# A change to a kernel

A Trainium2 kernel in raw Bass. Each change is traced through the code before it is run; then its result is given, and at the end why.

## The inputs

From the reference program:

~~~python
kernel_name = 'mk_lm_tower_d1_tok_ids768_r4_3e7bb3'
~~~

The reference program's inputs, by name, type and shape:

~~~text
x: int32 [64, 128]
fside_BSS_adj_cooc: float32 [64, 128, 128]
itok_BS_1_30519: int32 [64, 128]
fside_BSS_adj_het: float32 [64, 128, 128]
itok_BS_0_30521: int32 [64, 128]
fside_BSS_adj_isg: float32 [64, 128, 128]
itok_BS_1_30520: int32 [64, 128]
L0_tok_word_emb: float32 [30522, 192]
L0_tok_pos_emb: float32 [128, 192]
L0_tok_W_cooc: float32 [16, 192]
L0_tok_b_cooc: float32 [16]
L0_tok_W_het: float32 [16, 192]
L0_tok_b_het: float32 [16]
L0_tok_W_isg: float32 [16, 192]
L0_tok_b_isg: float32 [16]
L0_tok_W_proj: float32 [192, 240]
L0_tok_b_proj: float32 [192]
L0_tok_ln_gamma: float32 [192]
L0_tok_ln_beta: float32 [192]
L0_attn_w1: float32 [16, 3]
L0_attn_b1: float32 [16]
L0_attn_w2: float32 [16, 16]
L0_attn_b2: float32 [16]
L0_attn_w3: float32 [192, 16]
L0_attn_b3: float32 [192]
L0_attn_freq: float32 [16]
L0_attn_deltas_abs: float32 [192]
L0_attn_bias: float32 [192]
L0_ffn_Wr: float32 [8, 192]
L0_ffn_Wi: float32 [8, 768, 192]
L0_ffn_bi: float32 [8, 768]
L0_ffn_Wo: float32 [8, 192, 768]
L0_ffn_bo: float32 [8, 192]
~~~

## The kernel

This version passes the check below. Parts that the changes do not touch are left out, as marked.

~~~python
from contextlib import ExitStack
import concourse.bass as bass
from concourse import mybir
B, S, D = 64, 128, 192
V = 30522
GRAPHS, GD = 3, 16
E, F = 8, 768
D0 = 128
D1 = D - D0
PG = D1 + GRAPHS * GD
Q = 4
NQ = B // Q
FC = F // 128
WI, WO = 2 * F, FC * D
WE = WI + WO
UP, DOWN = WI + FC, WO + D
BLOB = UP + DOWN
XROW = 2 * D + 4
TS = 256
NT = (2 * B * S + E * (TS - 1)) // TS
NC = NT * TS // 128
CC = 8
NCH = D // CC
RING = 4
KG = GRAPHS * Q
QG = 4
GRP = QG * Q
NG = NQ // QG
W3 = 3
ROUNDS = -(-NT // W3)
PICKS = 8
NFFT = 2 * S
EPS_TOK, EPS_LN = 1e-12, 1e-5
TWO_PI = 6.283185307179586
# ... lines 35 to 37 left out
MAGIC = 12582912.0
SPARE = TS
def tower(nc, t, out):
    fp32, bf16, i32, u32 = mybir.dt.float32, mybir.dt.bfloat16, mybir.dt.int32, mybir.dt.uint32
    ALU, ACT, AX = mybir.AluOpType, mybir.ActivationFunctionType, mybir.AxisListType
    ctx = ExitStack()
    with ctx:
        def sb(name, shape, dt=fp32):
            return ctx.enter_context(nc.sbuf_tensor(name, shape, dt))
        def sem(name):
            return ctx.enter_context(nc.semaphore(name))
        def repeat(ap, at, n):
            dims = [list(d) for d in ap.ap]
            dims.insert(at, [0, n])
            return bass.AP(tensor=ap.tensor, offset=ap.offset, ap=dims)
        def reverse(ap):
            dims = [list(d) for d in ap.ap]
            step, n = dims[-1]
            dims[-1] = [-step, n]
            return bass.AP(tensor=ap.tensor, offset=ap.offset + step * (n - 1), ap=dims)
        def after(eng, semaphore, value):
            if not isinstance(value, int) or value > 0:
                eng.wait_ge(semaphore, value)
        def steps(eng, n, body, first=1, last=0):
            for it in range(first):
                body(it)
            with eng.Fori(first, n - last) as it:
                body(it)
            for it in range(n - last, n):
                body(it)
        out_rows = out[0:B * S, :].rearrange("(b s) d -> b s d", s=S)
        kpad_d = nc.dram_tensor("kpad_d", (D, NFFT), fp32).ap()
        xtab_d = nc.dram_tensor("xtab_d", (B * S, XROW // 2), fp32).ap()
        blob_d = nc.dram_tensor("blob_d", (E, 128, BLOB), fp32).ap()
        def parts(room):
            up_w, down_w = room[:, 0:UP], room[:, UP:BLOB]
            return (up_w[:, 0:WI // 2].bitcast(bf16), up_w[:, WI // 2:WI].bitcast(bf16), up_w[:, WI:UP],
                    down_w[:, 0:WO // 2].bitcast(bf16), down_w[:, WO // 2:WO].bitcast(bf16), down_w[:, WO:DOWN])
        ident = sb("ident", [128, 128])
        identb = sb("identb", [128, 128], bf16)
        tri = sb("tri", [128, 128], bf16)
        ones_b = sb("ones_b", [128, 128], bf16)
        zero_f = sb("zero_f", [128, 2, D])
        iota_f = sb("iota_f", [128, 256])
        cst = sb("cst", [128, 128 + 128 + 256 + 128 + 1 + NC + 2 * B])
        mean_w = sb("mean_w", [128, Q])
        cs = sb("cs", [128, 2, KG])
        ids_i = sb("ids_i", [128, 1 + GRAPHS, B], i32)
        wp0 = sb("wp0", [128, D])
        wp1 = sb("wp1", [PG, D])
        posb = sb("posb", [128, D])
        scale_shift = sb("scale_shift", [128, 2 * D])
        gamma, beta = scale_shift[:, 0:D], scale_shift[:, D:2 * D]
        wg = sb("wg", [128, 2, GRAPHS, GRAPHS * GD])
        gbias = sb("gbias", [128, 1])
        wr = sb("wr", [128, 3 * E])
        wr0, wr1 = wr[:, 0:E], wr[:, E:3 * E]
        junk = sb("junk", [128, 1])
        filt = sb("filt", [128, 2, 4])
        net = sb("net", [16, 16 + D + 3 + 16 + S])
        w2T, w3T, net_cols = net[:, 0:16], net[:, 16:16 + D], net[:, 16 + D:19 + D]
        w1T, net_z = net[0:3, 19 + D:35 + D], net[0:3, 35 + D:35 + D + S]
        kT = sb("kT", [128, 2, NFFT])
        emb_g = sb("emb_g", [128, 2, Q, D])
        ev_g = sb("ev_g", [128, 2, GRAPHS, Q, D])
        adj_s = sb("adj_s", [128, 2, GRAPHS, Q, 128])
        gt_s = sb("gt_s", [128, 2, KG])
        xt0 = sb("xt0", [128, 2, Q * 128])
        xt1 = sb("xt1", [128, 2, Q * 128])
        ys = sb("ys", [128, 2, Q, D])
        start = ys[:, :, :, :].rearrange("p a b d -> p (a b d)")
        pos, bproj = start[:, 0:D], start[:, D:2 * D]
        posT0, posT1 = start[:, 2 * D:2 * D + 128], start[0:D1, 2 * D + 128:2 * D + 256]
        dec = start[:, 2 * D + 256:2 * D + 512].rearrange("p (c t) -> p c t", c=2)
        sinb = start[0:16, 2 * D + 512:2 * D + 1152].rearrange("p (n t) -> p n t", n=5)
        stats = sb("stats", [128, GRP, 6])
        mv = sb("mv", [128, GRP, 2])
        rs = sb("rs", [128, 3, GRP])
        ln1 = sb("ln1", [128, Q])
        ln2 = sb("ln2", [128, 2, 2, Q])
        ln3 = sb("ln3", [128, 2, B])
        Hs = sb("Hs", [128, B, D])
        U_room = sb("U", [128, max(D * B, B * XROW // 2)])
        U = U_room[:, 0:D * B]
        Ut = U.rearrange("p (c b) -> p c b", b=B)
        wst = sb("wst", [128, WE])
        blob = sb("blob", [128, BLOB])
        xrow_f = U_room[:, 0:B * XROW // 2].rearrange("p (b x) -> p b x", b=B)
        xrow = U_room[:, 0:B * XROW // 2].bitcast(bf16).rearrange("p (b x) -> p b x", b=B)
        old_adj = adj_s[:, :, :, :, :].rearrange("p a j q h -> p (a j q h)")
        xn1 = old_adj[:, 3 * Q * 128:4 * Q * 128].rearrange("p (a n) -> p a n", a=2)
        xnT0 = old_adj[:, 0:2 * Q * 128].rearrange("p (a n) -> p a n", a=2)
        xnT1 = old_adj[:, 2 * Q * 128:3 * Q * 128].rearrange("p (a n) -> p a n", a=2)
        top = sb("top", [128, 2, Q, E])
        topi = sb("topi", [128, GRP, E], u32)
        wsm = sb("wsm", [128, 4, B])
        e01 = sb("e01", [128, 2, B])
        rt = ev_g[:, :, :, :, :].rearrange("p a g q d -> p (a g q d)")
        toep = rt[:, 0:RING * CC * 128].rearrange("p (a c t) -> p a c t", a=RING, c=CC)
        at = [0]
        def carve(n):
            at[0] += n
            assert at[0] <= 2 * GRAPHS * Q * D
            return rt[:, at[0] - n:at[0]]
        xn = carve(2 * Q * D).rearrange("p (a q d) -> p a q d", a=2, q=Q)
# ... lines 143 to 169 left out
        def carve_h(n):
            at_h[0] += n
            assert at_h[0] <= D * B
            return flat[:, at_h[0] - n:at_h[0]]
# ... lines 174 to 183 left out
        bank = [ctx.enter_context(nc.psum_tensor(f"bank{i}", [128, 512], fp32)) for i in range(8)]
# ... lines 185 to 205 left out
        gvec = sem("gvec")
        gt_ready = sem("gt_ready")
        gfeat = sem("gfeat")
        gfeat_ready = sem("gfeat_ready")
# ... lines 210 to 227 left out
        xn_t = sem("xn_t")
        xn1_ready = sem("xn1_ready")
        xnT_ready = sem("xnT_ready")
        logits = sem("logits")
        gap_ready = sem("gap_ready")
        exp_done = sem("exp_done")
        wts_done = sem("wts_done")
        hot_ready = sem("hot_ready")
        ranks = sem("ranks")
        eid_done = sem("eid_done")
        hot_1_ready = sem("hot_1_ready")
        hot_p_ready = sem("hot_p_ready")
        hot_q_ready = sem("hot_q_ready")
        pick_used = sem("pick_used")
        table = sem("table")
        ids_done = sem("ids_done")
        wi_in = [sem(f"wi_in{w}") for w in range(W3)]
        wo_in = [sem(f"wo_in{w}") for w in range(W3)]
        stage_done = sem("stage_done")
        xg_in = [sem(f"xg_in{w}") for w in range(W3)]
        xg_t = sem("xg_t")
        xgT_ready = sem("xgT_ready")
        up = sem("up")
        gelu = sem("gelu")
        hid = sem("hid")
        down = sem("down")
        biased = sem("biased")
        yo_ready = sem("yo_ready")
        scat = [sem(f"scat{h}") for h in range(2)]
        block = ctx.enter_context(nc.Block())
        N_LOADS = 16
        def store_expert(eng, e):
            eng.wait_ge(w_lo, e + 1)
            eng.dma_start(blob_d[bass.ds(e, 1), :, :].rearrange("e p x -> p (e x)"), blob[:, :]).then_inc(w_out, 16)
        @block.sync
        def _(sp):
            n = [0]
            def load(dst, src):
                n[0] += 1
                sp.dma_start(dst, src).then_inc(loaded, 16)
            sp.dma_start(ids_i[:, :, :], t["ids"].rearrange("p (j b) -> p j b", j=1 + GRAPHS)).then_inc(ids_in, 16)
            load(cst[:, :], t["cst"])
            load(wp0[:, :], t["WpT"][0:D0, :])
            load(wp1[:, :], t["WpT"][D0:D0 + PG, :])
            load(pos[:, :], t["pos"])
            load(bproj[:, :], t["b_proj"].partition_broadcast(128))
            load(scale_shift[:, :], t["gamma_beta"].partition_broadcast(128))
            for c, rows in ((0, D0), (1, D1)):
                own = bass.AP(tensor=wg, offset=c * GRAPHS * GRAPHS * GD,
                              ap=[[2 * GRAPHS * GRAPHS * GD, rows], [(GRAPHS + 1) * GD, GRAPHS], [1, GD]])
                load(own, t["WgT"][c * D0:c * D0 + rows, :].rearrange("d (j g) -> d j g", j=GRAPHS))
            load(gbias[D1:PG, :], t["gbias"])
            load(wr0, t["WrT"][0:D0, :])
            for h in range(2):
                load(wr1[h * D1:(h + 1) * D1, h * E:(h + 1) * E], t["WrT"][D0:D, :])
            load(filt[:, 0, 0:3], t["filt"][0:D0, :])
            load(filt[0:D1, 1, 0:3], t["filt"][D0:D, :])
            load(net[:, 0:19 + D], t["net"])
            load(net[0:3, 19 + D:35 + D + S], t["net_in"])
            assert n[0] == N_LOADS, n[0]
            def load_adj(i, p):
                for j in range(GRAPHS):
                    sp.dma_start(adj_s[:, p, j, :, :].rearrange("p r h -> p (r h)"),
                                 t["adj"][j][bass.ds(i * Q, Q), :, :].rearrange("b (c r) h -> (b c) (r h)", r=Q)).then_inc(adj_in[p], 16)
            def load_expert(e):
                sp.dma_start(wst[:, :], t["wsrc"][bass.ds(e, 1), :, :].rearrange("e p x -> p (e x)")).then_inc(w_in, 16)
                bi, bo = parts(blob)[2], parts(blob)[5]
                sp.dma_start(bi, t["bi"][bass.ds(e, 1), :, :].rearrange("e p x -> p (e x)")).then_inc(w_in, 16)
                sp.dma_start(bo,
                              t["bo"][bass.ds(e, 1), :, :].rearrange("e o x -> o (e x)").to_broadcast([128, D])).then_inc(w_in, 16)
            load_adj(0, 0)
            load_adj(1, 1)
            load_expert(0)
            with sp.Fori(0, NQ // 2 - 1) as it:
                for p in range(2):
                    sp.wait_ge(colsum, 2 * it + p + 1)
                    load_adj(2 * it + p + 2, p)
                sp.wait_ge(w_out, 16 * (it + 1))
                sp.sem_inc(sp_turn, 1)
                load_expert(it + 1)
            sp.wait_ge(kready, 2)
            sp.dma_start(kpad_d[0:D0, :], kT[:, 0, :]).then_inc(kpad_stored, 16)
            sp.dma_start(kpad_d[D0:D, :], kT[0:D1, 1, :]).then_inc(kpad_stored, 16)
            sp.wait_ge(kpad_stored, 32)
            def load_toep(c, s):
                src = bass.AP(tensor=kpad_d.tensor, offset=c * (CC * NFFT), ap=[[1, 128], [NFFT, CC], [1, 128]])
                sp.dma_start(toep[:, s, :, :], src).then_inc(toep_in[s], 16)
            sp.wait_ge(gvec, NQ)
            for s in range(RING):
                load_toep(s, s)
            store_expert(sp, E - 1)
            with sp.Fori(1, NCH // RING) as it:
                for s in range(RING):
                    sp.wait_ge(turned, it * RING + s + 1 - RING)
                    load_toep(it * RING + s, s)
            def store_rows(g):
                sp.dma_start(out_rows[bass.ds(g * GRP, GRP), :, :].rearrange("b s d -> s b d"),
                             Hs[:, bass.ds(g * GRP, GRP), :]).then_inc(h_out, 16)
                sp.wait_ge(wts_done, g + 1)
                sp.sem_inc(sp_turn, 1)
                sp.wait_ge(lo_done, QG * (g + 1))
                sp.sem_inc(sp_turn, 1)
                sp.dma_start(xtab_d[bass.ds(g * (GRP * S), GRP * S), :].rearrange("(b s) x -> s b x", s=S),
                             xrow_f[:, bass.ds(g * GRP, GRP), :]).then_inc(xrow_out, 16)
# ... lines 332 to 340 left out
            def expert(q):
                return sp.value_load(eid[0:1, bass.ds(q, 1)], min_val=0, max_val=E - 1)
            def load_up(e, w):
                sp.dma_start(wbuf[w][:, 0:UP], blob_d[bass.ds(e, 1), :, 0:UP].rearrange("e p x -> p (e x)")).then_inc(wi_in[w], 16)
            def load_down(e, w):
                sp.dma_start(wbuf[w][:, UP:BLOB], blob_d[bass.ds(e, 1), :, UP:BLOB].rearrange("e p x -> p (e x)")).then_inc(wo_in[w], 16)
# ... lines 347 to 374 left out
        def _(pool):
            def gathers(i):
                p = i % 2
                after(pool, emb_t, i - 1)
                for b in range(Q):
                    pool.indirect_dma_start(emb_g[:, p, b, :], None, t["word_emb"],
                                            bass.IndirectOffsetOnAxis(ap=ids_i[:, 0, i * Q + b:i * Q + b + 1], axis=0)).then_inc(emb_in[p], 16)
                after(pool, gvec, i - 1)
                for j in range(GRAPHS):
                    for b in range(Q):
                        pool.indirect_dma_start(ev_g[:, p, j, b, :], None, t["word_emb"],
                                                bass.IndirectOffsetOnAxis(ap=ids_i[:, 1 + j, i * Q + b:i * Q + b + 1], axis=0)).then_inc(ev_in[p], 16)
            pool.wait_ge(ids_in, 16)
            for i in range(NQ):
                gathers(i)
            def low(i, p):
                pool.wait_ge(ln_done, i + 1)
                after(pool, xn_t, i - 1)
                pool.sem_inc(pool_turn, 1)
                nc.gpsimd.tensor_copy(xn1[:, p, :].rearrange("p (b d) -> p b d", b=Q), xn[:, p, :, D0:D]).then_inc(xn1_ready, 1)
                pool.wait_ge(hi_done, i + 1)
                b = bass.ds(i * Q, Q)
                nc.gpsimd.tensor_tensor(xrow[:, b, D:D + D1], xn[:, p, :, D0:D], xrow[:, b, D0:D], ALU.subtract)
                nc.gpsimd.tensor_tensor(xrow[:, b, D + D1:2 * D], xn[:, p, :, 0:D0], xrow[:, b, 0:D0], ALU.subtract).then_inc(lo_done, 1)
            def lows(it):
                for p in range(2):
                    low(2 * it + p, p)
            steps(pool, NQ // 2, lows)
            def fetch(q, w):
                pool.wait_ge(stage_done, q + 1)
                pool.sem_inc(pool_turn, 1)
                for h in range(2):
                    pool.indirect_dma_start(xg_f[:, w, h, :], None, xtab_d,
                                            bass.IndirectOffsetOnAxis(ap=gi[:, w, h:h + 1], axis=0)).then_inc(xg_in[w], 16)
            def add_rows(q, p):
                for h in range(2):
                    after(pool, scat[h], 16 * q)
                pool.wait_ge(yo_ready, q + 1)
                pool.sem_inc(pool_turn, 1)
                for h in range(2):
                    pool.indirect_dma_start(out, bass.IndirectOffsetOnAxis(ap=si[:, p, h:h + 1], axis=0), yo[:, p, h, :], None,
                                            compute_op=ALU.add).then_inc(scat[h], 16)
            pool.wait_ge(xrow_out, 16 * NG)
# ... lines 418 to 421 left out
            def tiles(it):
                for w in range(W3):
                    q = W3 * it + w
                    if isinstance(q, int) and q >= NT:
                        break
                    if not (isinstance(q, int) and q + 2 >= NT):
                        fetch(q + 2, (w + 2) % W3)
                    if not (isinstance(q, int) and q < 2):
                        add_rows(q - 2, (w + 1) % W3)
            steps(pool, ROUNDS, tiles, last=1)
            for q in range(NT - 2, NT):
                add_rows(q, q % W3)
        @block.tensor
        def _(pe):
            mm = nc.tensor.matmul
            pe.wait_ge(loaded, 16 * N_LOADS)
            mm(bank[0][0:16, 0:128], w1T, net_z, start=True, stop=True).then_inc(filt_step, 1)
            nc.tensor.transpose(bank[1][:, 0:128], pos[:, 0:D0], cst[:, 0:128])
            nc.tensor.transpose(bank[1][0:D1, 128:256], pos[:, D0:D], cst[:, 0:128]).then_inc(pos_t, 1)
            pe.wait_ge(pos_ts, 1)
            mm(bank[2][:, 0:D], posT0[:, :], wp0[:, :], start=True, stop=False)
            mm(bank[2][:, 0:D], posT1[:, :], wp1[0:D1, :], start=False, stop=True).then_inc(pos_t, 1)
            pe.wait_ge(filt_in, 1)
            mm(bank[0][0:16, 128:256], w2T, sinb[:, 3, :], start=True, stop=True).then_inc(filt_step, 1)
            pe.wait_ge(filt_in, 2)
            mm(bank[0][:, 256:384], w3T[:, 0:D0], sinb[:, 4, :], start=True, stop=True)
            mm(bank[0][0:D1, 384:512], w3T[:, D0:D], sinb[:, 4, :], start=True, stop=True).then_inc(filt_step, 1)
            pe.wait_ge(kready, 2)
            pe.wait_ge(pos_done, 1)
            pe.wait_ge(cast_done, 1)
            def column_means(n, i, p):
                pe.wait_ge(adj_in[p], 16 * GRAPHS * n)
                after(pe, cs_ready, i)
                for j in range(GRAPHS):
                    k = p * KG + j * Q
                    for r in range(Q):
                        last = mm(bank[0][:, k:k + Q], adj_s[:, p, j, r, :], mean_w[:, :], start=r == 0, stop=r == Q - 1)
                last.then_inc(colsum, 1)
            def turn_embeddings(it, i, p):
                after(pe, xt_ready, i)
                pe.wait_ge(emb_in[p], 16 * Q * (it + 1))
                for b in range(Q):
                    nc.tensor.transpose(bank[1][:, b * 128:(b + 1) * 128], emb_g[:, p, b, 0:D0], ident[:, :])
                    last = nc.tensor.transpose(bank[2][0:D1, b * 128:(b + 1) * 128], emb_g[:, p, b, D0:D], ident[:, :])
                last.then_inc(emb_t, 1)
            def graph_vectors(it, i, p):
                pe.wait_ge(cs_ready, i + 1)
                after(pe, gfeat_ready, i)
                pe.wait_ge(ev_in[p], 16 * KG * (it + 1))
                for j in range(GRAPHS):
                    for b in range(Q):
                        k = j * Q + b
                        mm(bank[3][:, k:k + 1], ev_g[:, p, j, b, 0:D0], cs[:, p, k:k + 1], start=True, stop=True)
                        last = mm(bank[3][0:D1, 16 + k:17 + k], ev_g[:, p, j, b, D0:D], cs[:, p, k:k + 1], start=True, stop=True)
                last.then_inc(gvec, 1)
            def graph_features(i):
                pe.wait_ge(gt_ready, i + 1)
                for j in range(GRAPHS):
                    for c, n in ((0, D0), (1, D1)):
                        last = mm(bank[3][D1:PG, 256:256 + Q], wg[0:n, c, j, :], gt_s[0:n, c, j * Q:(j + 1) * Q],
                                  start=j == 0 and c == 0, stop=j == GRAPHS - 1 and c == 1)
                last.then_inc(gfeat, 1)
            def project(i, p):
                after(pe, proj_read, i - 1)
                pe.wait_ge(gfeat_ready, i + 1)
                for b in range(Q):
                    ps = bank[4 + 2 * p + b // 2][:, (b % 2) * D:(b % 2 + 1) * D]
                    mm(ps, xt0[:, p, b * 128:(b + 1) * 128], wp0[:, :], start=True, stop=False)
                    last = mm(ps, xt1[0:PG, p, b * 128:(b + 1) * 128], wp1[:, :], start=False, stop=True)
                last.then_inc(proj, 1)
            def pair(it):
                for p in range(2):
                    i = 2 * it + p
                    turn_embeddings(it, i, p)
                    if not (isinstance(i, int) and i == NQ - 1):
                        column_means(it + 1 + p, i + 1, 1 - p)
                    graph_vectors(it, i, p)
                    graph_features(i)
                    project(i, p)
            column_means(1, 0, 0)
            steps(pe, NQ // 2, pair, last=1)
            pe.wait_ge(rows_done, NQ)
            def chunk(it, s):
                c = it * RING + s
                pe.wait_ge(turned, c + 1)
                for k in range(CC):
                    n = 2 if k < CC - 1 else 1
                    last = mm(bank[6 + s % 2][:, k * B:(k + n) * B], tp[:, s % 2, k, :],
                              Ut[:, bass.ds(c * CC + k, n), :].rearrange("p c b -> p (c b)"), start=True, stop=True)
                last.then_inc(conv, 1)
            for s in range(RING):
                if s >= 2:
                    pe.wait_ge(conv_read, s - 1)
                chunk(0, s)
            with pe.Fori(1, NCH // RING) as it:
                for s in range(RING):
                    pe.wait_ge(conv_read, it * RING + s - 1)
                    chunk(it, s)
            def turn_quad(i, p):
                pe.wait_ge(ln_done, i + 1)
                pe.wait_ge(xn1_ready, i + 1)
                after(pe, xnT_ready, i)
                for b in range(Q):
                    nc.tensor.transpose(bank[1][:, b * 128:(b + 1) * 128], xn[:, p, b, 0:D0], ident[:, :])
                for h in range(Q // 2):
                    last = nc.tensor.transpose(bank[2][:, h * 128:(h + 1) * 128], xn1[:, p, h * 128:(h + 1) * 128], ident[:, :])
                last.then_inc(xn_t, 1)
            def score(i, s):
                p = s % 2
                pe.wait_ge(xnT_ready, i + 1)
                after(pe, gap_ready, i - QG + 1)
                for h in range(Q // 2):
                    mm(bank[3 + s][:, h * 2 * E:(h + 1) * 2 * E], xnT1[:, p, h * 128:(h + 1) * 128], wr1, start=True, stop=False)
                    for b in (2 * h, 2 * h + 1):
                        last = mm(bank[3 + s][:, b * E:(b + 1) * E], xnT0[:, p, b * 128:(b + 1) * 128], wr0, start=False, stop=b % 2 == 1)
                last.then_inc(logits, 1)
            def rank(g):
                pe.wait_ge(hot_ready, g + 1)
                hot = ohb[:, :, bass.ds(g * GRP, GRP)]
                for to, w in ((7, tri), (0, ones_b)):
                    to_g = bank[to][:, :].rearrange("p (e b) -> p e b", e=E)[:, :, bass.ds(g * GRP, GRP)]
                    last = mm(to_g, w[:, :], hot, start=True, stop=True)
                last.then_inc(ranks, 1)
            turn_quad(0, 0)
            def routes(g):
                for s in range(QG):
                    i = QG * g + s
                    if not (isinstance(i, int) and i == NQ - 1):
                        turn_quad(i + 1, (s + 1) % 2)
                    score(i, s)
                    if s == QG - 1 and not (isinstance(g, int) and g == 0):
                        rank(g - 1)
            steps(pe, NG, routes, last=1)
            rank(NG - 1)
            mm(bank[6][:, 0:NC], zero_f[:, 0, 0:128], iota_f[:, 0:NC], start=True, stop=False)
            with pe.Fori(0, B // PICKS) as it:
                for a in range(2):
                    pe.wait_ge(hot_p_ready, 2 * it + a + 1)
                    pe.wait_ge(hot_q_ready, 2 * it + a + 1)
                    for r in range(PICKS):
                        last = mm(bank[6][:, 0:NC], hot_p[:, a, r, :], hot_q[:, a, r, :], start=False, stop=False)
                    last.then_inc(pick_used, 1)
            mm(bank[6][:, 0:NC], zero_f[:, 0, 0:128], iota_f[:, 0:NC], start=False, stop=True).then_inc(table, 1)
            pe.wait_ge(ids_done, 1)
            xT_ps = bank[0][:, :].bitcast(bf16)
            def turn_rows(it, w):
                pe.wait_ge(xg_in[w], 32 * (it + 1))
                for h in range(2):
                    for c in range(3):
                        last = nc.tensor.transpose(xT_ps[:, c * TS + h * 128:c * TS + h * 128 + 128],
                                                   xg[:, w, h, c * 128:(c + 1) * 128], identb[:, :])
                last.then_inc(xg_t, 1)
            def up_tile(it, w):
                q = W3 * it + w
                hi, lo = parts(wbuf[w])[0:2]
                pe.wait_ge(xgT_ready, q + 1)
                pe.wait_ge(wi_in[w], 16 * (it + 1))
                x0, x1, x2 = (xgT[:, w, c, :] for c in range(3))
                for f in range(FC):
                    if f % 2 == 0:
                        after(pe, gelu, FC // 2 * (q - 1) + f // 2 + 1)
                    ps = bank[2 + f // 2][:, (f % 2) * TS:(f % 2 + 1) * TS]
                    a = slice(f * 128, (f + 1) * 128)
                    r = slice(F + f * 128, F + (f + 1) * 128)
                    mm(ps, hi[:, a], x0, start=True, stop=False)
                    mm(ps, hi[:, a], x2, start=False, stop=False)
                    mm(ps, lo[:, a], x0, start=False, stop=False)
                    mm(ps, hi[:, r], x1, start=False, stop=False)
                    last = mm(ps, lo[0:D1, r], x1[0:D1, :], start=False, stop=True)
                    if f % 2:
                        last.then_inc(up, 1)
            def down_tile(it, w):
                q = W3 * it + w
                hi, lo = parts(wbuf[w])[3:5]
                pe.wait_ge(wo_in[w], 16 * (it + 1))
                pe.wait_ge(hid, q + 1)
                after(pe, biased, q - W3 + 1)
                for h in range(2):
                    ps = bank[5 + w][:, h * D:(h + 1) * D]
                    for f in range(FC):
                        c = slice(f * D, (f + 1) * D)
                        n = slice(h * 128, (h + 1) * 128)
                        mm(ps, hh[w][:, f, n], hi[:, c], start=f == 0, stop=False)
                        mm(ps, hh[w][:, f, n], lo[:, c], start=False, stop=False)
                        last = mm(ps, hl[w][:, f, n], hi[:, c], start=False, stop=f == FC - 1)
                last.then_inc(down, 1)
            turn_rows(0, 0)
            def tiles(it):
                for w in range(W3):
                    q = W3 * it + w
                    if isinstance(q, int) and q >= NT:
                        break
                    up_tile(it, w)
                    if not (isinstance(q, int) and q + 1 >= NT):
                        turn_rows(it + (w + 1) // W3, (w + 1) % W3)
                    if not (isinstance(q, int) and q == 0):
                        down_tile(it if w else it - 1, (w - 1) % W3)
            steps(pe, ROUNDS, tiles, last=1)
            down_tile((NT - 1) // W3, (NT - 1) % W3)
        @block.scalar
        def _(act):
            f = nc.scalar.activation
            act.wait_ge(pos_t, 1)
            f(posT0[:, :], bank[1][:, 0:128], ACT.Copy)
            f(posT1[:, :], bank[1][0:D1, 128:256], ACT.Copy).then_inc(pos_ts, 1)
            for n in range(2):
                act.wait_ge(filt_arg, n + 1)
                f(sinb[:, 3 + n, :], sinb[:, 2, :], ACT.Sin).then_inc(filt_in, 1)
            act.wait_ge(cast_done, 1)
            act.wait_ge(loaded, 16 * N_LOADS)
            trow = cst[:, 512:640]
            f(dec[:, 0, :], trow, ACT.Exp, scale=filt[:, 0, 3:4])
            f(dec[0:D1, 1, :], trow[0:D1, :], ACT.Exp, scale=filt[0:D1, 1, 3:4]).then_inc(dec_done, 1)
            def column_copy(i, p):
                act.wait_ge(colsum, i + 1)
                after(act, gvec, i - 1)
                f(cs[:, p, :], bank[0][:, p * KG:(p + 1) * KG], ACT.Copy).then_inc(cs_ready, 1)
            def embedding_copy(i, p):
                act.wait_ge(emb_t, i + 1)
                after(act, proj, i - 1)
                f(xt0[:, p, :], bank[1][:, :], ACT.Copy)
                f(xt1[0:D1, p, :], bank[2][0:D1, :], ACT.Copy).then_inc(xt_ready, 1)
            def graphs(i, p):
                act.wait_ge(gvec, i + 1)
                f(gt_s[:, 0, :], bank[3][:, 0:KG], ACT.Copy)
                f(gt_s[0:D1, 1, :], bank[3][0:D1, 16:16 + KG], ACT.Copy).then_inc(gt_ready, 1)
                act.wait_ge(gfeat, i + 1)
                f(xt1[D1:PG, p, :].rearrange("p (b s) -> p b s", b=Q), repeat(bank[3][D1:PG, 256:256 + Q], 2, 128), ACT.Relu,
                  bias=gbias[D1:PG, :]).then_inc(gfeat_ready, 1)
            def normal(i, p):
                act.wait_ge(ln_ready, i + 1)
                for b in range(Q):
                    last = f(Ut[:, :, bass.ds(i * Q + b, 1)].rearrange("p c b -> p (c b)"),
                             Hs[:, bass.ds(i * Q + b, 1), :].rearrange("p b d -> p (b d)"), ACT.Identity,
                             scale=ln2[:, p, 0, b:b + 1], bias=ln2[:, p, 1, b:b + 1])
                last.then_inc(rows_done, 1)
            def split_hi(e):
                act.wait_ge(w_in, 48 * (e + 1))
                f(parts(blob)[0], wst[:, 0:WI], ACT.Copy)
                f(parts(blob)[3], wst[:, WI:WE], ACT.Copy).then_inc(w_hi, 1)
            def pairs(it):
                for p in range(2):
                    i = 2 * it + p
                    embedding_copy(i, p)
                    if not (isinstance(i, int) and i == NQ - 1):
                        column_copy(i + 1, 1 - p)
                    graphs(i, p)
                    if p:
                        split_hi(it)
                    if not (isinstance(i, int) and i == 0):
                        normal(i - 1, 1 - p)
                if not (isinstance(it, int) and it > 0):
                    store_expert(act, it)
            column_copy(0, 0)
            steps(act, NQ // 2, pairs, last=1)
            def turn(it, s):
                act.wait_ge(toep_in[s], 16 * (it + 1))
                after(act, conv, it * RING + s - 1)
                f(tp[:, s % 2, :, :], reverse(toep[:, s, :, :]), ACT.Copy).then_inc(turned, 1)
            turn(0, 0)
            turn(0, 1)
            normal(NQ - 1, 1)
            for s in range(2, RING):
                turn(0, s)
            with act.Fori(1, NCH // RING) as it:
                for s in range(RING):
                    turn(it, s)
            def row_parts(i, p):
                after(act, xn_t, i - 1)
                after(act, lo_done, i - 1)
                for b in range(Q):
                    last = f(xn[:, p, b, :], Hs[:, bass.ds(i * Q + b, 1), :].rearrange("p b d -> p (b d)"), ACT.Identity,
                             scale=ln3[:, 0, bass.ds(i * Q + b, 1)], bias=ln3[:, 1, bass.ds(i * Q + b, 1)])
                last.then_inc(ln_done, 1)
                act.wait_ge(ln_done, i + 1)
                f(xrow[:, bass.ds(i * Q, Q), 0:D], xn[:, p, :, :], ACT.Copy).then_inc(hi_done, 1)
            def turned_parts(i, p):
                act.wait_ge(xn_t, i + 1)
                after(act, logits, i - 1)
                f(xnT0[:, p, :], bank[1][:, :], ACT.Copy)
                f(xnT1[:, p, :], bank[2][:, 0:2 * 128], ACT.Copy).then_inc(xnT_ready, 1)
            def gap_exp(g):
                act.wait_ge(gap_ready, QG * (g + 1))
                f(wsm[:, 1, bass.ds(g * GRP, GRP)], wsm[:, 0, bass.ds(g * GRP, GRP)], ACT.Exp).then_inc(exp_done, 1)
            act.wait_ge(moments_done, 1)
            row_parts(0, 0)
            def groups(g):
                for s in range(QG):
                    i = QG * g + s
                    if not (isinstance(i, int) and i == NQ - 1):
                        if s == 1 and isinstance(g, int) and g == 0:
                            act.wait_ge(moments_done, 2)
                        if s == QG - 1:
                            act.wait_ge(moments_done, g + 3)
                        row_parts(i + 1, (s + 1) % 2)
                    turned_parts(i, s % 2)
                    if s == 2 and not (isinstance(g, int) and g == 0):
                        gap_exp(g - 1)
            steps(act, NG, groups, last=1)
            gap_exp(NG - 1)
            f(junk[:, :], mean_w[:, 0:1], ACT.Gelu)
            def hots(it):
                for a in range(2):
                    n = 2 * it + a
                    act.wait_ge(hot_1_ready, n + 1)
                    after(act, pick_used, n - 1)
                    for r in range(PICKS):
                        b, k = bass.ds(n * (PICKS // 2) + r // 2, 1), r % 2
                        last = f(hot_p[:, a, r, :], hot_1[:, a, r, :], ACT.Copy, scale=row_v[:, b, k])
                    last.then_inc(hot_p_ready, 1)
            steps(act, B // PICKS, hots)
            act.wait_ge(h_out, 16 * (NG + 1))
            def hidden(q, w):
                bi = parts(wbuf[w])[2]
                for c in range(0, FC, 2):
                    act.wait_ge(up, FC // 2 * q + c // 2 + 1)
                    for d in (c, c + 1):
                        ps = bank[2 + c // 2][:, (d % 2) * TS:(d % 2 + 1) * TS]
                        f(hh[w][:, d, :], ps, ACT.Gelu, bias=bi[:, d:d + 1])
                        last = f(hf[w][:, d, :], ps, ACT.Gelu, bias=bi[:, d:d + 1])
                    last.then_inc(gelu, 1)
            def tiles(it):
                for w in range(W3):
                    q = W3 * it + w
                    if isinstance(q, int) and q >= NT:
                        break
                    after(act, down, q - W3 + 1)
                    hidden(q, w)
            steps(act, ROUNDS, tiles, last=1)
        @block.vector
        def _(dve):
            v = nc.vector
            fence = dve.drain
            dve.wait_ge(loaded, 16 * N_LOADS)
            v.tensor_copy(ident[:, :], cst[:, 0:128])
            v.tensor_copy(identb[:, :], cst[:, 0:128])
            v.tensor_copy(tri[:, :], cst[:, 128:256])
            v.tensor_copy(iota_f[:, :], cst[:, 256:512])
            v.memset(ones_b[:, :], 1.0)
            v.memset(zero_f[:, :, :], 0.0)
            v.memset(mean_w[:, :], 0.0)
            for h in range(2):
                v.memset(wr1[h * D1:(h + 1) * D1, (1 - h) * E:(2 - h) * E], 0.0)
            fence()
            for b in range(Q):
                v.memset(mean_w[b * 128 // Q:(b + 1) * 128 // Q, b:b + 1], 1.0 / 128)
            v.memset(kT[:, :, S:NFFT], 0.0)
            for j in range(GRAPHS):
                for k in range(GRAPHS):
                    if k != j:
                        v.memset(wg[:, :, j, k * GD:(k + 1) * GD], 0.0)
            v.tensor_scalar(filt[:, 0, 3:4], filt[:, 0, 0:1], -1.0, None, ALU.mult)
            v.tensor_scalar(filt[0:D1, 1, 3:4], filt[0:D1, 1, 0:1], -1.0, None, ALU.mult).then_inc(cast_done, 1)
            for n in range(2):
                dve.wait_ge(filt_step, n + 1)
                fence()
                v.tensor_scalar(sinb[:, 0, :], bank[0][0:16, n * 128:(n + 1) * 128], net_cols[:, n:n + 1], net_cols[:, 2:3], ALU.add, ALU.mult)
                fence()
                v.tensor_scalar(sinb[:, 1, :], sinb[:, 0, :], 1.0 / TWO_PI, MAGIC, ALU.mult, ALU.add)
                fence()
                v.tensor_scalar(sinb[:, 1, :], sinb[:, 1, :], MAGIC, None, ALU.subtract)
                src = sinb[:, 0, :]
                if n:
                    dve.wait_ge(filt_in, n)
                for c in (C1, C2, C3):
                    fence()
                    v.scalar_tensor_tensor(sinb[:, 2, :], sinb[:, 1, :], -c, src, ALU.mult, ALU.add)
                    src = sinb[:, 2, :]
                fence()
                v.tensor_scalar(sinb[:, 2, :], sinb[:, 2, :], 3.1415925, -3.1415925, ALU.min, ALU.max).then_inc(filt_arg, 1)
            dve.wait_ge(filt_step, 3)
            dve.wait_ge(dec_done, 1)
            for c, n in ((0, D0), (1, D1)):
                kk = kT[0:n, c, 0:S]
                v.tensor_scalar(kk, bank[0][0:n, 256 + 128 * c:384 + 128 * c], filt[0:n, c, 1:2], 1.0 / NFFT, ALU.add, ALU.mult)
                fence()
                v.tensor_tensor(kk, kk, dec[0:n, c, :], ALU.mult)
                fence()
                v.tensor_tensor(kT[0:n, c, S - 1:S], kT[0:n, c, S - 1:S], filt[0:n, c, 2:3], ALU.add).then_inc(kready, 1)
            dve.wait_ge(pos_t, 2)
            v.tensor_tensor(posb[:, :], bank[2][:, 0:D], bproj[:, :], ALU.add).then_inc(pos_done, 1)
            def rsqrt(n, out_ap, eps):
                y, t, x = rs[:, 0, 0:n], rs[:, 1, 0:n], rs[:, 2, 0:n]
                v.tensor_scalar(x, mv[:, 0:n, 1], eps, None, ALU.add)
                fence()
                v.tensor_scalar(y.bitcast(i32), x.bitcast(i32), 1, None, ALU.logical_shift_right)
                v.tensor_scalar(x, x, -0.5, None, ALU.mult)
                fence()
                v.tensor_scalar(y.bitcast(i32), y.bitcast(i32), -1.0, float(0x5F3759DF), ALU.mult, ALU.add)
                for step in range(3):
                    fence()
                    v.tensor_tensor(t, y, y, ALU.mult)
                    fence()
                    v.tensor_tensor(t, t, x, ALU.mult)
                    fence()
                    v.scalar_tensor_tensor(out_ap if step == 2 else y, t, 1.5, y, ALU.add, ALU.mult)
                fence()
            def aggregate(n):
                fence()
                for b in range(n):
                    v.bn_aggr(mv[:, b, :], stats[:, b, :])
                fence()
            def moments(n, src):
                for b in range(n):
                    v.bn_stats(stats[:, b, :], src(b))
                aggregate(n)
            def rows(i, p):
                dve.wait_ge(proj, i + 1)
                for h in range(Q // 2):
# ... lines 831 to 848 left out
            def split_lo(e):
                dve.wait_ge(w_hi, e + 1)
                hi_up, lo_up, _, hi_down, lo_down, _ = parts(blob)
                v.tensor_tensor(lo_up, wst[:, 0:WI], hi_up, ALU.subtract)
                v.tensor_tensor(lo_down, wst[:, WI:WE], hi_down, ALU.subtract).then_inc(w_lo, 1)
            def pairs(it):
                rows(2 * it, 0)
                if not (isinstance(it, int) and it > 0):
                    split_lo(it)
                rows(2 * it + 1, 1)
            steps(dve, NQ // 2, pairs, last=1)
            split_lo(E - 1)
            def add_conv(it, s):
                c = it * RING + s
                dve.wait_ge(conv, c + 1)
                h = Hs[:, :, bass.ds(c * CC, CC)]
                v.tensor_tensor(h, h, bank[6 + s % 2][:, :].rearrange("p (c b) -> p b c", b=B), ALU.add).then_inc(conv_read, 1)
# ... lines 866 to 869 left out
            fence()
            def row_stats(first, places):
                for b in places:
                    v.bn_stats(stats[:, b, :], Hs[:, bass.ds(first + b, 1), :].rearrange("p b d -> p (b d)"))
            def scales(first, n):
                aggregate(n)
                at_g = bass.ds(first, n)
                rsqrt(n, ln3[:, 0, at_g], EPS_LN)
                v.scalar_tensor_tensor(ln3[:, 1, at_g], mv[:, 0:n, 0], -1.0, ln3[:, 0, at_g], ALU.mult, ALU.mult).then_inc(moments_done, 1)
                fence()
            def choices(i, s):
                dve.wait_ge(logits, i + 1)
                lg = bank[3 + s][:, 0:Q * E].rearrange("p (b e) -> p b e", b=Q)
                for b in range(Q):
                    v.max(top[:, s % 2, b, :], lg[:, b, :])
                fence()
                v.tensor_tensor(wsm[:, 0, bass.ds(i * Q, Q)], top[:, s % 2, :, 1], top[:, s % 2, :, 0], ALU.subtract)
                for b in range(Q):
                    last = v.max_index(topi[:, s * Q + b, :], top[:, s % 2, b, :], lg[:, b, :])
                last.then_inc(gap_ready, 1)
            def group_choices(g):
                fence()
                for k in range(2):
                    v.tensor_copy(e01[:, k, bass.ds(g * GRP, GRP)], topi[:, :, k])
            def shares(g):
                b = bass.ds(g * GRP, GRP)
                dve.wait_ge(exp_done, g + 1)
                v.tensor_scalar(wsm[:, 2, b], wsm[:, 1, b], 1.0, None, ALU.add)
                fence()
                v.reciprocal(wsm[:, 3, b], wsm[:, 2, b])
                fence()
                v.tensor_copy(xrow_f[:, b, D], wsm[:, 3, b])
                v.scalar_tensor_tensor(xrow_f[:, b, D + 1], wsm[:, 1, b], 1.0, wsm[:, 3, b], ALU.subtract, ALU.mult).then_inc(wts_done, 1)
            def hot_experts(g):
                b = bass.ds(g * GRP, GRP)
                for k in range(2):
                    v.tensor_tensor(oh[k][:, :, b], repeat(iota_f[:, 0:E], 2, GRP), repeat(e01[:, k, b], 1, E), ALU.is_equal)
            def hot_sum(g):
                b = bass.ds(g * GRP, GRP)
                v.tensor_tensor(ohb[:, :, b], oh[0][:, :, b], oh[1][:, :, b], ALU.add).then_inc(hot_ready, 1)
            v.memset(onesf, 1.0)
            for first, n in ((0, 2 * Q), (2 * Q, GRP - 2 * Q), (GRP, GRP)):
                row_stats(first, range(n))
                scales(first, n)
            halves = [range(0, GRP // 2), range(GRP // 2, GRP)]
            def groups(g):
# ... lines 916 to 950 left out
            fence()
            iota_t = bass.AP(tensor=iota_f, offset=0, ap=[[256, 128], [1, NT], [0, E]])
            v.tensor_tensor(eidf, iota_t, repeat(cnt[:, 2, :], 1, NT), ALU.is_ge)
            fence()
# ... lines 955 to 981 left out
            def hots(it):
                for a in range(2):
                    n = 2 * it + a
                    b = bass.ds(n * (PICKS // 2), PICKS // 2)
                    def one_hot(out, places, width):
                        return v.tensor_tensor(out, repeat(iota_f[:, 0:width], 1, PICKS),
                                               places[:, b, :].rearrange("p b k -> p (b k)").unsqueeze(2).to_broadcast([128, PICKS, width]),
                                               ALU.is_equal)
                    after(dve, hot_p_ready, n - 1)
                    one_hot(hot_1[:, a, :, :], slp, 128).then_inc(hot_1_ready, 1)
                    after(dve, pick_used, n - 1)
                    one_hot(hot_q[:, a, :, :], slq, NC).then_inc(hot_q_ready, 1)
# ... lines 994 to 1007 left out
            def stage_tile(q, w):
                v.tensor_copy(gi[:, w, :], id_g[:, bass.ds(2 * q, 2)]).then_inc(stage_done, 1)
            def transposed(q, w):
                dve.wait_ge(xg_t, q + 1)
                v.tensor_copy(xgT[:, w, :, :], bank[0][:, :].bitcast(bf16)[:, 0:3 * TS].rearrange("p (c n) -> p c n", c=3)).then_inc(xgT_ready, 1)
            def weights(q, w):
                for h in range(2):
                    v.scalar_tensor_tensor(wk[:, w, h:h + 1], xg_f[:, w, h, D + 1:D + 2], row_k[:, bass.ds(2 * q + h, 1)],
                                           xg_f[:, w, h, D:D + 1], ALU.mult, ALU.add)
            def split_hidden(q, w, blocks):
                for c in blocks:
                    dve.wait_ge(gelu, FC // 2 * q + c // 2 + 1)
                    last = v.tensor_tensor(hl[w][:, c:c + 2, :], hf[w][:, c:c + 2, :], hh[w][:, c:c + 2, :], ALU.subtract)
                return last
            def bias_out(q, w):
                for h in range(2):
                    after(dve, scat[h], 16 * (q - W3 + 1))
                dve.wait_ge(down, q + 1)
                v.tensor_copy(si[:, w, :], id_s[:, bass.ds(2 * q, 2)])
                v.tensor_tensor(yo[:, w, :, :], bank[5 + w][:, 0:2 * D].rearrange("p (h d) -> p h d", h=2),
                                repeat(parts(wbuf[w])[5], 1, 2), ALU.add).then_inc(biased, 1)
                fence()
                for h in range(2):
                    last = v.tensor_scalar(yo[:, w, h, :], yo[:, w, h, :], wk[:, w, h:h + 1], None, ALU.mult)
                last.then_inc(yo_ready, 1)
# ... lines 1033 to 1053 left out
def kernel(**inputs):
# ... lines 1055 to 1058 left out
    L = "L0_tok_"
# ... lines 1060 to 1063 left out
    cst = np.concatenate([np.eye(128, dtype=np.float32), (r[:, None] < r[None, :]).astype(np.float32),
                          np.tile(np.arange(256, dtype=np.float32), (128, 1)), np.tile(t[::-1], (128, 1)), r[:, None],
# ... lines 1066 to 1069 left out
    wiT = Wi.transpose(0, 2, 1)
    rest = wiT[:, D0:, :]
    wsrc = np.concatenate([wiT[:, :D0, :], np.concatenate([rest, rest], axis=1),
                           Wo.transpose(0, 2, 1).reshape(E, FC, 128, D).transpose(0, 2, 1, 3).reshape(E, 128, FC * D)], axis=2)
    ids = np.stack([a["x"], a["itok_BS_1_30519"], a["itok_BS_0_30521"], a["itok_BS_1_30520"]])
# ... lines 1075 to 1089 left out
    }
    nc = bacc.Bacc("TRN2", target_bir_lowering=False, num_devices=1)
    feeds, handles = {}, {}
    for name, x in arrays.items():
        feeds[f"in_{name}"] = np.ascontiguousarray(x)
        handles[name] = nc.dram_tensor(f"in_{name}", x.shape, mybir.dt.from_np(x.dtype), kind="ExternalInput").ap()
    handles["adj"] = [handles[f"adj{j}"] for j in range(GRAPHS)]
    out = nc.dram_tensor("out_0", (B * S + SPARE, D), mybir.dt.float32, kind="ExternalOutput").ap()
    tower(nc, handles, out)
# ... lines 1099 to 1101 left out
~~~

## The check

Each version is built for the chip and then run in the instruction-level simulator with its race detector on. The run must end, and the outputs must be finite and agree with the reference within bounds. A version can fail by a data race, a semaphore race, a deadlock, NaN or inf, wrong values, a read of memory that it has not written, or a refusal by the build. The simulator fills memory that was never written with NaN and refuses most reads of bytes that still belong to an earlier tile.

## Change 1, to the kernel above

~~~diff
--- before.py
+++ after.py
@@ -88,7 +88,7 @@
         posb = sb("posb", [128, D])
         scale_shift = sb("scale_shift", [128, 2 * D])
         gamma, beta = scale_shift[:, 0:D], scale_shift[:, D:2 * D]
-        wg = sb("wg", [128, 2, GRAPHS, GRAPHS * GD])
+        wg = sb("wg", [128, 2, GRAPHS, 128])
         gbias = sb("gbias", [128, 1])
         wr = sb("wr", [128, 3 * E])
         wr0, wr1 = wr[:, 0:E], wr[:, E:3 * E]
@@ -272,9 +272,10 @@
             load(pos[:, :], t["pos"])
             load(bproj[:, :], t["b_proj"].partition_broadcast(128))
             load(scale_shift[:, :], t["gamma_beta"].partition_broadcast(128))
-            for c, rows in ((0, D0), (1, D1)):
-                own = bass.AP(tensor=wg, offset=c * GRAPHS * GRAPHS * GD,
-                              ap=[[2 * GRAPHS * GRAPHS * GD, rows], [(GRAPHS + 1) * GD, GRAPHS], [1, GD]])
+            pitch = 2 * GRAPHS * 128
+            for c, first, rows in ((0, 0, D0), (1, 128 - D1, D1)):
+                own = bass.AP(tensor=wg, offset=first * pitch + c * GRAPHS * 128 + D1,
+                              ap=[[pitch, rows], [128 + GD, GRAPHS], [1, GD]])
                 load(own, t["WgT"][c * D0:c * D0 + rows, :].rearrange("d (j g) -> d j g", j=GRAPHS))
             load(gbias[D1:PG, :], t["gbias"])
             load(wr0, t["WrT"][0:D0, :])
@@ -472,13 +473,13 @@
                     for b in range(Q):
                         k = j * Q + b
                         mm(bank[3][:, k:k + 1], ev_g[:, p, j, b, 0:D0], cs[:, p, k:k + 1], start=True, stop=True)
-                        last = mm(bank[3][0:D1, 16 + k:17 + k], ev_g[:, p, j, b, D0:D], cs[:, p, k:k + 1], start=True, stop=True)
+                        last = mm(bank[3][:, 16 + k:17 + k], ev_g[:, p, j, b, D - 128:D], cs[:, p, k:k + 1], start=True, stop=True)
                 last.then_inc(gvec, 1)
             def graph_features(i):
                 pe.wait_ge(gt_ready, i + 1)
                 for j in range(GRAPHS):
-                    for c, n in ((0, D0), (1, D1)):
-                        last = mm(bank[3][D1:PG, 256:256 + Q], wg[0:n, c, j, :], gt_s[0:n, c, j * Q:(j + 1) * Q],
+                    for c in range(2):
+                        last = mm(bank[3][:, 256:256 + Q], wg[:, c, j, :], gt_s[:, c, j * Q:(j + 1) * Q],
                                   start=j == 0 and c == 0, stop=j == GRAPHS - 1 and c == 1)
                 last.then_inc(gfeat, 1)
             def project(i, p):
@@ -587,7 +588,7 @@
                     mm(ps, hi[:, a], x2, start=False, stop=False)
                     mm(ps, lo[:, a], x0, start=False, stop=False)
                     mm(ps, hi[:, r], x1, start=False, stop=False)
-                    last = mm(ps, lo[0:D1, r], x1[0:D1, :], start=False, stop=True)
+                    last = mm(ps, lo[:, r], x1, start=False, stop=True)
                     if f % 2:
                         last.then_inc(up, 1)
             def down_tile(it, w):
@@ -644,7 +645,7 @@
             def graphs(i, p):
                 act.wait_ge(gvec, i + 1)
                 f(gt_s[:, 0, :], bank[3][:, 0:KG], ACT.Copy)
-                f(gt_s[0:D1, 1, :], bank[3][0:D1, 16:16 + KG], ACT.Copy).then_inc(gt_ready, 1)
+                f(gt_s[:, 1, :], bank[3][:, 16:16 + KG], ACT.Copy).then_inc(gt_ready, 1)
                 act.wait_ge(gfeat, i + 1)
                 f(xt1[D1:PG, p, :].rearrange("p (b s) -> p b s", b=Q), repeat(bank[3][D1:PG, 256:256 + Q], 2, 128), ACT.Relu,
                   bias=gbias[D1:PG, :]).then_inc(gfeat_ready, 1)
@@ -766,10 +767,11 @@
             for b in range(Q):
                 v.memset(mean_w[b * 128 // Q:(b + 1) * 128 // Q, b:b + 1], 1.0 / 128)
             v.memset(kT[:, :, S:NFFT], 0.0)
+            v.memset(wg[0:128 - D1, 1, :, :], 0.0)
             for j in range(GRAPHS):
-                for k in range(GRAPHS):
-                    if k != j:
-                        v.memset(wg[:, :, j, k * GD:(k + 1) * GD], 0.0)
+                for c, first in ((0, 0), (1, 128 - D1)):
+                    v.memset(wg[first:128, c, j, 0:D1 + j * GD], 0.0)
+                    v.memset(wg[first:128, c, j, D1 + (j + 1) * GD:128], 0.0)
             v.tensor_scalar(filt[:, 0, 3:4], filt[:, 0, 0:1], -1.0, None, ALU.mult)
             v.tensor_scalar(filt[0:D1, 1, 3:4], filt[0:D1, 1, 0:1], -1.0, None, ALU.mult).then_inc(cast_done, 1)
             for n in range(2):
~~~

### Trace

1. The hunks in order.
- `wg` goes from `[128, 2, 3, 48]` to `[128, 2, 3, 128]`.
- The two `own` loads get pitch 768, a column start of D1 = 64, and partitions 64..127 for c = 1.
- `graph_vectors` writes `bank[3][:, 16 + k]` on 128 partitions from `ev_g` columns 64..191.
- `graph_features` contracts 128 rows for both c and writes `bank[3][:, 256:260]` on 128 partitions.
- `up_tile` uses all 128 rows of `lo[:, r]` and `x1`.
- `graphs` copies all 128 partitions into `gt_s[:, 1, :]`.
- The vector engine zeroes `wg` with a new set of memsets.
- No semaphore or count changes.

2. Space. `wg` grows from 1152 to 3072 bytes per partition, by 1920. The printed `sb` allocations after the change come to 48786 words, 195144 bytes. The Trainium skill's SBUF page gives about 208 KiB usable. The gap is about 17,700 bytes. Some lines are left out, so the complete total cannot be formed, but the change takes only 1920 bytes of room.

3. Load addressing. One partition row of `wg` is 2 * 3 * 128 = 768 elements, equal to `pitch`, so dim 0 steps exactly one partition.
- For c = 0 the offset is 64. With j step 128 + 16 = 144, the columns are 64..79 in j = 0, 80..95 in j = 1 (208 = 128 + 80), and 96..111 in j = 2 (352 = 256 + 96).
- For c = 1 the offset is 64 * 768 + 384 + 64: partition 64, block c = 1, column 64. It has 64 rows, ending at partition 127.
The source has 128 and 64 rows of 3 by 16, so the shapes agree. The DMA count is 6 + 2 + 1 + 1 + 2 + 2 + 2 = 16, still `N_LOADS`.

4. Is every word of `wg` written before the wide stationary read? `v.memset(wg[0:128 - D1, 1, :, :], 0.0)` covers partitions 0..63 of c = 1. For c = 0 on 0..127, and c = 1 on 64..127, the memsets cover:
- j = 0: columns 0..63 and 80..127.
- j = 1: columns 0..79 and 96..127.
- j = 2: columns 0..95 and 112..127.
The gaps are exactly the three loaded ranges. Nothing is missing and no loaded weight is overwritten. No slice is empty.

5. Ordering of these writes. The vector block begins with `dve.wait_ge(loaded, 16 * N_LOADS)`. The memsets are mutually disjoint, so they need no fence among themselves. TensorE waits for both `loaded` and `cast_done`. The latter is incremented by the last `tensor_scalar`, after all memsets on the vector queue, which the Trainium skill's PSUM page describes as strict FIFO. The first `graph_features` is behind that wait.

6. Does the shifted embedding slice line up with the shifted weights? `D - 128` is 64, so output partition m is embedding column 64 + m. Partitions 64..127 carry columns 128..191, and c = 1 weights for rows 128..191 sit on partitions 64..127. Partitions 0..63 carry columns 64..127 again, multiplied by zero in `wg[0:64, 1]`. Columns 64..127 are already counted once through c = 0, so nothing is doubled. The gathered rows and `cs` are real data, so zero times a finite number adds zero.

7. Output placement. Stationary column 64 + 16j + g yields partition 64 + 16j + g, and the old form had output start 64 with column 16j + g. The result is the same. Other stationary columns are zero, so partitions 0..63 and 112..127 receive zeros. ACT still reads `bank[3][D1:PG, 256:256 + Q]`, partitions 64..111, and the bias slice is unchanged.

8. `gt_s` in c = 1, upper half: who writes it? `f(gt_s[:, 1, :], bank[3][:, 16:16 + KG], ACT.Copy).then_inc(gt_ready, 1)` writes all partitions and 12 columns. The matmuls fill columns 16..27 on all 128 partitions, k = 0..11. TensorE waits `gt_ready >= i + 1`: 1 for i = 0, 8 for i = 7, 16 for i = 15. For reuse, ACT has waited `gfeat >= i` in the previous `graphs` before rewriting `gt_s`.

9. Bank 3 collisions and reuse. At i = 0 the vectors are written, `gvec` becomes 1, and ACT reads twice. Only `gt_ready` = 1 releases the feature group; both ACT copies precede it in FIFO. For i = 1, `after(pe, gfeat_ready, i)` requires 1, after ACT's Relu read. At i = 15 it requires 15. The extra quadrants are therefore never touched by TensorE while ACT reads. Later use by `score` comes behind `ln_done` and `xnT_ready`, which follow the projections.

10. Does the wider feature group disturb accumulation bits? Each vector matmul is a complete start/stop group. The feature group starts once at j = 0, c = 0, then accumulates five matmuls over the same 128 partitions and 4 columns. No other start falls on bank 3 inside it. The clear affects bits and not data, by the Trainium skill's PSUM page, and columns 0..27 have been read by then.

11. `lo[:, r]` with full `x1`. `xrow` holds hi of columns 0..191, then in `D:D + D1` the low part of columns 128..191. Chunk c = 1 is bf16 columns 128..255: partitions 0..63 hold high parts, 64..127 low parts of the same columns. `np.concatenate([rest, rest], axis=1)` repeats the weights on both halves, and `split_lo` writes `lo_up` on all 128 partitions. The added product is low weight times low activation for matching features, the formerly omitted second-order term. It is a valid and tiny contribution, not a duplicate of the leading product.

12. Are those added operands ready? The existing `mm(ps, hi[:, r], x1, ...)` already uses full `x1`, behind `xgT_ready >= q + 1`. `load_up` moves all 128 partitions of `0:UP`, including `lo`, behind `wi_in[w]`. Tile q = 0 waits for 16; q = 35 has it = 11, w = 2 and waits 192; q = 70 has it = 23, w = 1 and waits 384. The `wbuf` definition is among the left-out lines, but its use through `parts` and full-row loads is printed.

13. Operand legality. The new matmuls have at most 128 rows and 128 stationary columns, with outputs starting at partition 0 within one bank. Memsets start at partition 0 or 64, in SBUF. The ACT copy reads PSUM and writes fp32 SBUF. These operands satisfy the partition and bank limits.

14. Forecast: no fault emerged. The riskiest new access is the 128-row read of `wg[:, 1, j, :]`, which would fail on unwritten rows or double-count columns 64..127. `v.memset(wg[0:128 - D1, 1, :, :], 0.0)` closes both. The low-low term only refines the result. The version should pass.

Verdict before the run: it passes the check (chance of passing: 93 in 100).

### Result

The version passed the check. It also gave the right result on a Trainium2 chip.

## Why change 1 passed

A near version failed with a data race:

~~~text
RaceCondition: Single-core race (core 0)
WRITE(wg) without proper synchronization with prior op WRITE(wg) which is DVE instruction #15, but this WRITE is only synchronized with DVE instructions through #9.
Prior Instruction I-4601 : DVE Memset out=[dt.float32@wg_set+384:[[768, 64], [1, 384]]] mode=Const constant=0 
Current Instruction I-4602 : DVE Memset out=[dt.float32@wg_set:[[768, 128], [384, 2], [1, 64]]] mode=Const constant=0 
~~~

From that version to this one:

~~~diff
--- before.py
+++ after.py
@@ -770,6 +770,7 @@
             v.memset(wg[0:128 - D1, 1, :, :], 0.0)
             for j in range(GRAPHS):
-                v.memset(wg[:, :, j, 0:D1 + j * GD], 0.0)
-                v.memset(wg[:, :, j, D1 + (j + 1) * GD:128], 0.0)
+                for c, first in ((0, 0), (1, 128 - D1)):
+                    v.memset(wg[first:128, c, j, 0:D1 + j * GD], 0.0)
+                    v.memset(wg[first:128, c, j, D1 + (j + 1) * GD:128], 0.0)
             v.tensor_scalar(filt[:, 0, 3:4], filt[:, 0, 0:1], -1.0, None, ALU.mult)
             v.tensor_scalar(filt[0:D1, 1, 3:4], filt[0:D1, 1, 0:1], -1.0, None, ALU.mult).then_inc(cast_done, 1)
~~~

The easiest break is in the zeroing of `wg`, where one block-wide memset is followed by narrower ones with no `fence()` between.

`v.memset(wg[0:128 - D1, 1, :, :], 0.0)` owns partitions 0..63 of c = 1. The loop `for c, first in ((0, 0), (1, 128 - D1)):` starts c = 1 at partition 64, so no byte is written twice.

The near version used `v.memset(wg[:, :, j, 0:D1 + j * GD], 0.0)`. Its message gives the prior write as 64 partitions, 384 elements from offset 384, and the current one as 128 partitions, both c blocks, 64 columns. They share partitions 0..63, c = 1, j = 0, columns 0..63.

The counts fit. Nine vector writes precede the `fence()`. Four `mean_w` memsets, the `kT` memset and the new one bring the count to #15, while the current write is synchronized only through #9.

The deciding rule comes from the message: a later DVE write to the same bytes needs synchronization, even when both store zero. The values stay right because the gaps left by the memsets are exactly the loaded 16-column ranges, and the zero weights cancel the repeated embedding columns 64..127.

The trace in hindsight. The forecast was right. Step 5 decided it: the memsets are disjoint and so need no fence among themselves, the property the near version lost. Step 4 supplies the ranges that prove it. Recounted and matching: 16 loads, 48786 words or 195144 bytes, 1920 bytes of growth, gaps 64..79, 80..95 and 96..111, and waits 16, 192 and 384. Step 12 rested in part on the left-out `wbuf` definition, and step 2 on an incomplete space total; the build and the run settle both. The pass also settles that the added low-by-low product stays within the bounds.

To carry over. When a memset over a whole block is added beside narrower memsets of the same tensor on the vector engine, intersect their partition and column ranges; any shared bytes need a fence (an explicit drain) between the two writes, or a wait there that covers the first, even if both store the same constant.
